# Recurrent layer with top-2 experts, then causal latent attention layer

A Trainium2 kernel in raw Bass, and a series of changes to it. Each change is traced through the code, then its result is given.

The kernel records its work as `Step` objects, each on one of five lanes (`sp`, `pe`, `act`, `dve`, `pool`), with an `after` list of steps it waits for and a `q.key` that ranks it. Layer 0 normalizes each of eight batches, routes tokens to two experts, scatters them into `Xs`, runs a state-space path per batch, and sends 39 tiles of 256 tokens through the experts before `combine` gathers the results from `Ys`. Layer 1 is written as generators per batch and head group: projections, row maxima, causal attention with a maximum row, and a tail. Buffers and PSUM banks come from `Ring` objects, where `take` returns the steps that last used a buffer and `give` names the steps the next taker waits for. Later buffers are laid over earlier ones, and their rings start with lists such as `moe_done` or `every` that hold the earlier users.

## The inputs

The reference program's inputs, by name, type and shape:

~~~text
L0_attn_x: float32 [8, 512, 128]
L0_attn_Wz: float32 [128, 128]
L0_attn_bz: float32 [128]
L0_attn_Wx: float32 [128, 128]
L0_attn_bx: float32 [128]
L0_attn_WB: float32 [128, 16]
L0_attn_bB: float32 [16]
L0_attn_WC: float32 [128, 16]
L0_attn_bC: float32 [16]
L0_attn_Wdt: float32 [128, 128]
L0_attn_bdt: float32 [128]
L0_attn_A_log: float32 [128, 16]
L0_attn_Wout: float32 [128, 128]
L0_attn_bout: float32 [128]
L0_ffn_router_w: float32 [8, 128]
L0_ffn_w1_w: float32 [8, 512, 128]
L0_ffn_w1_b: float32 [8, 512]
L0_ffn_w2_w: float32 [8, 128, 512]
L0_ffn_w2_b: float32 [8, 128]
L0_ffn_wg_w: float32 [8, 512, 128]
L0_ffn_wg_b: float32 [8, 512]
L1_attn_WQ: float32 [128, 128]
L1_attn_WK: float32 [128, 128]
L1_attn_WV: float32 [128, 128]
L1_ffn_w_ln1: float32 [128]
L1_ffn_Wq: float32 [128, 1024]
L1_ffn_Wkva: float32 [128, 48]
L1_ffn_Wkvb: float32 [16, 512]
L1_ffn_Wo: float32 [1024, 128]
L1_ffn_w_ln2: float32 [128]
L1_ffn_Wgate: float32 [128, 8]
L1_ffn_expert_bias: float32 [8]
L1_ffn_Wg: float32 [8, 128, 64]
L1_ffn_Wu: float32 [8, 128, 64]
L1_ffn_Wd: float32 [8, 64, 128]
L1_ffn_sWg: float32 [1, 128, 64]
L1_ffn_sWu: float32 [1, 128, 64]
L1_ffn_sWd: float32 [1, 64, 128]
~~~

## The kernel

This version passes the check below. Parts that the changes do not touch are left out, as marked.

~~~python
from contextlib import ExitStack
import numpy as np
import concourse.bass as bass
from concourse import mybir
ACT = mybir.ActivationFunctionType
ALU = mybir.AluOpType
AX = mybir.AxisListType
BF16 = mybir.dt.bfloat16
F32 = mybir.dt.float32
F32R = mybir.dt.float32r
I32 = mybir.dt.int32
U32 = mybir.dt.uint32
B, L, D, N = 8, 512, 128, 16
TB = L // 128
NT = B * TB
E0, F0 = 8, 512
TILE = 256
NTILE = 2 * B * L // TILE + E0 - 1
CLUMP = 3
WIDE = 28
KG, KS, KM, KM0 = 12.0, 33.0, 6.0, 20.0
FC = F0 // 128
H, DH, R, ROPE, NOPE = 16, 64, 16, 32, 32
E1, I1 = 8, 64
EPS = 1e-5
THETA = 100000.0
BIG = 1e30
TABLES = {ACT.Exp: ("exp",), ACT.Tanh: ("exp", "gelu"), ACT.Gelu: ("gelu",), ACT.Ln: ("ln",)}
SWITCH = 40.0
LAG = {"pe": 197.0, "dve": 130.0, "act": 152.0, "pool": 70.0, "sp": 2500.0}
TO = {"pe": 80.0, "dve": 0.0, "act": 0.0, "pool": 25.0, "sp": 0.0}
class Step:
    func = None
    def __init__(self, lane, emit, after, ns, key, sem, inc, lag):
        self.lane, self.emit, self.ns, self.key = lane, emit, ns, key
        self.after = [a for a in after if a is not None]
        self.sem, self.inc, self.lag, self.value = sem, inc, lag, None
class Queues:
    def __init__(self, sems):
        self.sems, self.steps, self.key = sems, [], 0.0
    def add(self, lane, emit, after=(), ns=100.0, sem=None, lag=None):
        lag = lag or LAG[lane]
        s = Step(lane, emit, after, ns, (self.key, len(self.steps)), sem or self.sems[lane], 16 if sem else 1, lag)
        self.steps.append(s)
        return s
# ... lines 46 to 98 left out
    def __init__(self, nc):
        self.nc, self.at = nc, -(-nc.sbuf_base // 64) * 64
# ... lines 101 to 108 left out
class Ring:
    def __init__(self, bufs, after=()):
        self.bufs, self.i, self.last = list(bufs), 0, [tuple(after)] * len(bufs)
    def take(self):
        k = self.i % len(self.bufs)
        self.i += 1
        free = self.last[k]
        assert free is not None, "taken before it was handed back"
        self.last[k] = None
        return self.bufs[k], list(free), k
    def give(self, k, *steps):
        assert self.last[k] is None
        self.last[k] = steps
def host_constants():
# ... lines 123 to 139 left out
    keys[0:32], keys[64:96] = np.tile(cos, (2, 1)), np.tile(sin, (2, 1))
    cos, sin = np.repeat(cos, 8, 0), np.repeat(sin, 8, 0)
    first = np.tile(8.0 - np.arange(8, dtype=np.float32), (128, 1))
    keep = np.ones((128, 8, NT), np.float32)
    keep[:, :, 0] = 0
    start = np.tile(TILE * np.arange(NTILE, dtype=np.float32), (128, 1))
# ... lines 146 to 155 left out
def col(width):
    out, at = {}, 0
    for name, n in width:
        out[name] = (at, at + n)
        at += n
    return out, at
CP, CP_N = col([("ident", 128), ("first", 8)])
CA, CA_N = col([("gather", 128), ("keep", 8 * NT), ("start", NTILE), ("spread", 1024)])
CQ, CQ_N = col([("cos", L), ("sin", L), ("keys", L), ("half", 512)])
CB, CB_N = col([("tri", 128), ("mask", L)])
WA, WA_N = col([("z", 128), ("x", 128), ("dt", 128), ("B", 128), ("C", 128), ("router", 8)])
WQ, WQ_N = col([("rope", 512), ("key", 128)])
WM, WM_N = col([("g", 640), ("u", 640), ("v", 128)])
BV, BV_N = col([("z", 1), ("x", 1), ("B", 1), ("C", 1), ("dt", 1), ("A", 16), ("ln1", 1), ("ln2", 1)])
WF, WF_N = col([("out", 128), ("bout", 128)])
WG, WG_N = col([("qT", 128), ("kT", 128), ("down", 640), ("ebias", 8)])
GN = F0 + FC
UN = 2 * F0 + FC + D
def host_layout(x):
# ... lines 175 to 179 left out
    out["wa"] = cat(g("L0_attn_Wz"), g("L0_attn_Wx"), g("L0_attn_Wdt"), np.tile(wB, (1, 8)), np.tile(wC, (1, 8)),
                    g("L0_ffn_router_w").T)
    rep = lambda v: np.tile(v, 8).reshape(128, 1)
# ... lines 183 to 188 left out
    row = lambda v: np.tile(v.reshape(1, -1), (128, 1))
# ... lines 190 to 212 left out
def recurrent_moe_block(nc, a, dbg=None):
# ... lines 214 to 216 left out
    sem = lambda name: ctx.enter_context(nc.semaphore(name))
    q = Queues({lane: sem("s_" + lane) for lane in ("sp", "pe", "act", "dve", "pool")})
    def cols(ap):
        n = 1
        for s in ap.shape[1:]:
            n *= s
        return n
    def act(out, in_, func, after=(), bias=None, scale=1.0):
        ns = 0.833 * cols(in_) + 90 + 90 * ((bias is not None) + (not isinstance(scale, float)))
        kw = {} if bias is None else {"bias": bias}
        s = q.add("act", lambda e: e.activation(out, in_, func, scale=scale, **kw), after, ns)
        s.func = func
        return s
    def tt(lane, out, x, y, op, after=()):
        ns = (cols(out) + 66) / 0.96 if lane == "dve" else 2.1 * cols(out) + 150
        return q.add(lane, lambda e: e.tensor_tensor(out, x, y, op), after, ns)
    def ts(lane, out, x, s1, s2, op0, op1=None, after=(), half=True):
        c = cols(out)
        ns = (c * (0.5 if half else 1) + 66 + 60 * (not isinstance(s1, float)) + 60 * isinstance(s2, bass.AP)) / 0.96 if lane == "dve" else 0.9 * c + 150
        kw = {} if op1 is None else {"op1": op1}
        return q.add(lane, lambda e: e.tensor_scalar(out, x, s1, s2, op0=op0, **kw), after, ns)
    def stt(out, x, s, y, op0, op1, after=()):
        return q.add("dve", lambda e: e.scalar_tensor_tensor(out, x, s, y, op0, op1), after, (cols(out) + 80) / 0.96)
    def copy(out, x, after=(), half=False):
        return q.add("dve", lambda e: e.tensor_copy(out, x), after, (cols(out) * (0.5 if half else 1) + 66) / 0.96)
    def reduce(out, x, op, after=()):
        return q.add("dve", lambda e: e.tensor_reduce(out, x, AX.X, op), after, (cols(x) + 66) / 0.96)
    def dma(out, in_, slot, after=(), ns=None, lag=2500.0):
        raw = lambda x: x.bitcast(F32) if x.dtype == F32R else x
        return q.add("sp", lambda e: e.dma_start(raw(out), raw(in_)), after, ns or 60.0, sem=slot, lag=lag)
    def memset(lane, ap, v, after=()):
        return q.add(lane, lambda e: e.memset(ap, v), after, 60 + cols(ap) * 0.8)
    def mm(parts, after=()):
        ns = 0.0
        for o, w, x, _, _ in parts:
            n = cols(x)
            if w.dtype == F32:
                ns += max(4 * n * 0.4167, 213) / (4 if w.shape[1] <= 32 and len(parts) % 4 == 0 else 1)
            elif w.dtype == F32R:
                ns += n * 0.4167 if n >= 256 else 213
            else:
                ns += max(n * 0.4167, 58)
        def emit(e):
            for o, w, x, start, stop in parts:
                i = e.matmul(o, w, x, start=start, stop=stop, skip_group_check=True)
            return i
        return q.add("pe", emit, after, ns)
    def transposes(parts, after=()):
        def emit(e):
            for o, x, i in parts:
                r = e.transpose(o, x, i)
            return r
        return q.add("pe", emit, after, 110.0 * len(parts))
    def f(t):
        return t.bitcast(F32)
    def split(hi, lo, src, after, lo_lane="pool", hi_lane="act", lo_after=()):
        h = act(hi, src, ACT.Copy, after) if hi_lane == "act" else copy(hi, src, after)
        l = tt(lo_lane, lo, src, f(hi), ALU.subtract, [h, *lo_after])
        return h, l
    def three(out, w, x):
        (wh, wl), (xh, xl) = w, x
        return [(out, wh, xh), (out, wh, xl), (out, wl, xh)]
    def group(parts):
        n = len(parts)
        return [(o, w, x, i == 0, i == n - 1) for i, (o, w, x) in enumerate(parts)]
    X = sb("X", [128, NT, D])
    XN = sb("XN", [128, NT, D])
# ... lines 284 to 336 left out
    yt_b = [(i, sb(f"yt{i}", [128, 2, 128])) for i in range(3)]
    place.at = region_w
    wq_h, wq_l = sb("wq_h", [128, WQ_N], F32R), sb("wq_l", [128, WQ_N], F32R)
    wl_h, wl_l = sb("wl_h", [128, H * R], F32R), sb("wl_l", [128, H * R], F32R)
# ... lines 341 to 347 left out
    ebias = sb("ebias", [128, 8])
    tail_w = place.at
    raw_w = sb("raw_w", [128, WM_N])
    raw_g = sb("raw_g", [128, WG_N])
    raw_n = sb("raw_n", [128, 1280])
    raw_h = sb("raw_h", [128, 512])
    raw_q = sb("raw_q", [128, WQ_N])
    end_raw, place.at = place.at, tail_w
    assert end_raw <= end_ssm
    yT_b = [(sb(f"yTh{i}", [128, L], F32R), sb(f"yTl{i}", [128, L], F32R)) for i in range(3)]
    pk_b = [sb(f"pk{i}", [128, L], F32R) for i in range(6)]
    rt_b = [sb(f"rt{i}", [128, L]) for i in range(5)]
    qg_b = [sb(f"qg{i}", [128, 8, L], F32R) for i in range(3)]
    KH_b = [sb(f"KH{i}", [128, L], F32R) for i in range(2)]
    KL_b = [sb(f"KL{i}", [128, L], F32R) for i in range(2)]
    v1_b = [sb(f"v1{i}", [128, TB, 132]) for i in range(2)]
    vl_b = [sb(f"vl{i}", [128, TB, 32]) for i in range(2)]
    pt_b = [sb(f"pt{i}", [128, L]) for i in range(5)]
    qm_b = [(sb(f"qmh{i}", [128, L], F32R), sb(f"qml{i}", [128, L], F32R)) for i in range(1)]
    nm_b = [(sb(f"nmx{i}", [128, 16]), sb(f"nmt{i}", [16, 128], F32R)) for i in range(3)]
    row_b = [sb(f"row{i}", [1, L], F32R) for i in range(2)]
    ones2 = sb("ones2", [1, 128], F32R)
    ysb_b = [sb(f"ysb{i}", [128, L]) for i in range(1)]
    yn_b = [sb(f"yn{i}", [128, TB, 128]) for i in range(1)]
    yf_b = [sb(f"yf{i}", [128, 2, L]) for i in range(1)]
    s1_b = [sb(f"s1{i}", [128, TB, D]) for i in range(2)]
    start_h = place.at
    hm_b = [sb(f"hm{i}", [128, L]) for i in range(5)]
    end_h, place.at = place.at, start_h
    gt_b = [(i, sb(f"gt{i}", [128, D])) for i in range(12)]
    mo_b = [sb("mo0", [128, TB, D])]
    th_b = [sb("th0", [128, TB, D])]
    assert place.at <= end_h
    place.at = end_h
    cT_b = [sb(f"cT{i}", [16, L], F32R) for i in range(1)]
    rc_b = [sb(f"rc{i}", [128, 16]) for i in range(4)]
    rt8_b = [tuple(sb(f"rt8{i}{j}", [128, 32]) for j in range(5)) + (sb(f"rs8{i}", [128, 12]),) for i in range(1)]
    ch_b = [(sb(f"ch{i}", [128, 64], F32R),) for i in range(2)]
    wkr = ve
    s_in = [sem(f"s_in{i}") for i in range(12)]
    xin = a["x"].rearrange("b (t p) d -> p b t d", p=128)
    xo = a["out"].rearrange("b (t p) d -> p b t d", p=128)
    ident = cp[:, CP["ident"][0]:CP["ident"][1]]
    CAc = lambda name, lo=0, hi=None: ca[:, CA[name][0] + lo:(CA[name][1] if hi is None else CA[name][0] + hi)]
    raw_wa, raw_sp, raw_cb = wu_b[0][1][:, :WA_N], wu_b[1][1][:, :1024], ge_b[-1][:, :, :].rearrange("p c n -> p (c n)")[:, :CB_N]
    in_x = [dma(X[:, TB * 4 * i:TB * 4 * (i + 1), :].rearrange("p (b t) d -> p b t d", b=4), xin[:, 4 * i:4 * i + 4], s_in[i]) for i in range(2)]
# ... lines 394 to 399 left out
    in_wf = dma(wf[:, :], a["wf"], s_in[8])
    wa_done = split(wa_h[:, :], wa_l[:, :], raw_wa, [in_wa], lo_lane="dve")
    rw_done = copy(rw[:, :], raw_wa[:, WA["router"][0]:WA["router"][1]], [in_wa])
    sp_done = copy(spread[:, :], raw_sp, [in_sp])
    cb_done = act(cb[:, :], raw_cb, ACT.Copy, [in_cb])
    BVc = lambda name, i=0: bv[:, BV[name][0] + i:BV[name][0] + i + 1]
    bz2 = small[:, 0:1]
# ... lines 407 to 417 left out
    W = lambda name: (wa_h[:, WA[name][0]:WA[name][1]], wa_l[:, WA[name][0]:WA[name][1]])
    ps = [ctx.enter_context(nc.psum_tensor(f"ps{i}", [128, 512], F32)) for i in range(8)]
# ... lines 420 to 425 left out
    Xs = nc.dram_tensor("sorted_x", (NTILE * TILE, D), F32, kind="Internal").ap()
    Ys = nc.dram_tensor("sorted_y", (NTILE * TILE, D), F32, kind="Internal").ap()
# ... lines 428 to 433 left out
    def layer_norm(b, dst, after, extra_after=()):
        st, free, k = stat.take()
        T = slice(TB * b, TB * (b + 1))
# ... lines 437 to 450 left out
    def transpose_split(src, b, after):
        p, pf, pk = misc.take()
        t = transposes([(p[:, 128 * i:128 * (i + 1)], src[:, TB * b + i, :], ident) for i in range(TB)], [*after, *pf, in_cp])
        (h, l), xf, xk = xnT.take()
        hi = act(h[:, :], p[:, :], ACT.Copy, [t, *xf])
        lo = tt("dve", l[:, :], p[:, :], f(h[:, :]), ALU.subtract, [hi, *xf])
        misc.give(pk, lo)
        return (h, l), [hi, lo], xk
    def project(w, x, after):
        p, pf, pk = misc.take()
        m = mm(group(three(p[:, :], w, (x[0][:, :], x[1][:, :]))), [*after, *pf])
        return p, m, pk
# ... lines 463 to 471 left out
    def ssm_front(b, x, after):
        stk_i, free, stk_k = stacks.take()
        i, stk = stk_i
        x_last = []
        p, m, pk = project(W("dt"), x, after)
        x_last.append(m)
        t1, f1, k1 = tmp.take()
        t2, f2, k2 = tmp.take()
        ab = act(t1[:, :], p[:, :], ACT.Abs, [m, *f1], bias=BVc("dt"))
        rl = act(t2[:, :], p[:, :], ACT.Relu, [m, *f2], bias=BVc("dt"))
        misc.give(pk, ab, rl)
        ex = act(t1[:, :], t1[:, :], ACT.Exp, [ab], scale=-1.0)
        ln = act(t1[:, :], t1[:, :], ACT.Ln, [ex, c_one], bias=one)
        dt = tt("pool", t1[:, :], t1[:, :], t2[:, :], ALU.add, [ln, rl])
        tmp.give(k2, dt)
        hv, hf, hk = halves.take()
        dh, dl = split(hv[0][:, :], hv[1][:, :], t1[:, :], [dt, *hf])
        p, m, pk = project(W("x"), x, after)
        x_last.append(m)
        t3, f3, k3 = tmp.take()
        u = stt(t3[:, :], p[:, :], BVc("x"), t1[:, :], ALU.add, ALU.mult, [m, dt, *f3])
        misc.give(pk, u)
        tmp.give(k1, dh, dl, u)
        uh, ul = split(hv[2][:, :], hv[3][:, :], t3[:, :], [u, *hf])
        tmp.give(k3, uh, ul)
        moves = []
        for j in range(4):
            s0, r0 = (0, 64 * (j % 2))
            hi, lo = hv[2 * (j // 2)], hv[2 * (j // 2) + 1]
            moves.append([dma(stk[j][0:64, :], hi[r0:r0 + 64, :], s_w[i][2 * j], [(dh, uh)[j // 2], *free]),
                          dma(stk[j][64:128, :], lo[r0:r0 + 64, :], s_w[i][2 * j + 1], [(dl, ul)[j // 2], *free])])
        halves.give(hk, *[m for pair in moves for m in pair])
        (Br, Cr), bf, bk = bc_ring.take()
        p, m, pk = project(W("B"), x, after)
        x_last.append(m)
        eB = act(Br[:, :], p[:, :], ACT.Identity, [m, *bf], bias=BVc("B"))
        misc.give(pk, eB)
        p, m, pk = project(W("C"), x, after)
        x_last.append(m)
        eC = act(Cr[:, :], p[:, :], ACT.Identity, [m, *bf], bias=BVc("C"))
        misc.give(pk, eC)
        thz, zf, zk = thz_ring.take()
        p, m, pk = project(W("z"), x, after)
        x_last.append(m)
        ez = act(thz[:, :], p[:, :], ACT.Tanh, [m, c_bz, *zf], bias=bz2, scale=0.5)
        misc.give(pk, ez)
        return x_last, dict(stk=stk, stk_k=stk_k, moves=moves, Br=Br, Cr=Cr, bk=bk, eB=eB, eC=eC, thz=thz, zk=zk, ez=ez)
    def ssm_groups(b, w):
# ... lines 520 to 561 left out
        mo = mm([(p[:, 128 * t:128 * (t + 1)], yz[:, 128 * t:128 * (t + 1)], wout[:, :], True, True) for t in range(TB)], [g1, c_wout, *pf])
        tmp.give(gk, mo)
        s = tt("dve", S0[:, TB * b:TB * (b + 1), :], p[:, :].rearrange("p (t d) -> p t d", t=TB),
               wf[:, WF["bout"][0]:WF["bout"][1]].unsqueeze(1).to_broadcast([128, TB, 128]), ALU.add, [mo, in_wf, *xn_free[b]])
        misc.give(pk, s)
        return s
    xn_done = []
    s0_done = []
    lg_done = []
    fronts = {}
    def norm_route(b):
        q.key = -1.0
        nd = layer_norm(b, XN, [in_x[b // 4]])
        xn_done.append(nd)
        p, pf, pk = r_ga.take()
        t = transposes([(p[:, 128 * i:128 * (i + 1)], XN[:, TB * b + i, :], ident) for i in range(TB)], [*nd, *pf, in_cp])
        x, xf, xk = tmp.take()
        e = act(x[:, :], p[:, :], ACT.Copy, [t, *xf])
        r_ga.give(pk, e)
        p, pf, pk = r_ga.take()
        m = mm([(p[:, 8 * t:8 * (t + 1)], x[:, 128 * t:128 * (t + 1)], rw[:, :], True, True) for t in range(TB)], [e, rw_done, *pf])
        tmp.give(xk, m)
        c = copy(logit[:, TB * b:TB * (b + 1), :], p[:, :8 * TB].rearrange("p (t e) -> p t e", t=TB), [m])
        r_ga.give(pk, c)
        lg_done.append(c)
    def front(b):
        q.key = KS * (b - 1) - 10
        x, xs, xk = transpose_split(XN, b, xn_done[b])
        xl, fronts[b] = ssm_front(b, x, [*xs, *wa_done])
        xnT.give(xk, *xl)
    def pick(lg, oh1, oh2, m1, m2, t, r, first, after, n, t2):
        bc = lambda v: v.unsqueeze(2).to_broadcast([128, n, 8])
        fb = first.unsqueeze(1).to_broadcast([128, n, 8])
        x = lg
        w = list(after)
        out = []
        for oh, m in ((oh1, m1), (oh2, m2)):
            a1 = reduce(m, x, ALU.max, w)
            a2 = tt("dve", t, x, bc(m), ALU.is_equal, [a1])
            a3 = tt("dve", t, t, fb, ALU.mult, [a2])
            a4 = reduce(r, t, ALU.max, [a3])
            a5 = tt("dve", oh, t, bc(r), ALU.is_equal, [a4])
            out += [a1, a5]
            if oh is oh1:
                x = t2
                w = [stt(x, oh, -BIG, lg, ALU.mult, ALU.add, [a5]), a5]
        return out
    def route():
        q.key = 0.0
        first = cp[:, CP["first"][0]:CP["first"][1]]
        done = pick(logit[:, :, :], oh[0][:, :, :], oh[1][:, :, :], mx[0][:, :], mx[1][:, :], pick_t[:, :, :], pick_r[:, :], first, [*lg_done, in_cp], NT, pick_t2[:, :, :])
        d = tt("dve", pick_t[:, :, :], logit[:, :, :], mx[0][:, :].unsqueeze(2).to_broadcast([128, NT, 8]), ALU.subtract, done)
        e = act(pick_t[:, :, :], pick_t[:, :, :], ACT.Exp, [d])
        s = reduce(pick_r[:, :], pick_t[:, :, :], ALU.add, [e])
# ... lines 616 to 656 left out
    def expert_weights(dst, src, slot, i, after):
        def load(e):
            r = e.value_load(texp_i[0:1, i:i + 1], min_val=0, max_val=E0 - 1)
            return e.dma_start(dst[:, :], src[bass.ds(r, 1), :, :].rearrange("e p n -> p (e n)"))
        return q.add("sp", load, after, 300.0, sem=slot, lag=4000.0)
    def moe_in(i, scattered, table):
        (k, wg), wf_, wr = wg_ring.take()
        lw = expert_weights(wg, a["weg"], s_wg[k], i, [table, *wf_])
        (xk_, xt), xf, xr = xt_ring.take()
        lx = dma(xt[:, :, :], Xs[TILE * i:TILE * (i + 1), :].rearrange("(j p) d -> p j d", p=128), s_xt[xk_], [*scattered, *xf])
        p, pf, pk = r_eo.take()
        t = transposes([(p[:, 128 * j:128 * (j + 1)], xt[:, j, :], ident) for j in range(2)], [lx, in_cp, *pf])
        xt_ring.give(xr, t)
        xT, tf, tk = xT_ring.take()
        cx = act(xT[:, :], p[:, 0:TILE], ACT.Copy, [t, *tf])
        r_eo.give(pk, cx)
        ge, ef, ek = ge_ring.take()
        evs, mms = [], []
        for c in range(0, FC, 2):
            pg, gf, gk = r_ga.take()
            m = mm([(pg[:, TILE * n:TILE * (n + 1)], wg[:, 128 * (c + n):128 * (c + n + 1)], xT[:, :], True, True) for n in range(2)], [lw, cx, *gf])
            mms.append(m)
            e = [act(ge[:, c + n, :], pg[:, TILE * n:TILE * (n + 1)], ACT.Identity, [m, *ef], bias=wg[:, F0 + c + n:F0 + c + n + 1]) for n in range(2)]
            r_ga.give(gk, *e)
            evs += e
        wg_ring.give(wr, *evs, *mms)
        return dict(xT=xT, tk=tk, ge=ge, ek=ek, evs=evs, mms=mms, cx=cx)
    def moe_out(i, st, table):
        (k, wu), uf, ur = wu_ring.take()
        lw = expert_weights(wu, a["weu"], s_wu[k], i, [table, *uf])
        xT, ge = st["xT"], st["ge"]
        hd, hf, hk = hd_ring.take()
        muls, mms = [], []
        for c in range(0, FC, 2):
            pa, af, ak = r_ga.take()
            m = mm([(pa[:, TILE * n:TILE * (n + 1)], wu[:, 128 * (c + n):128 * (c + n + 1)], xT[:, :], True, True) for n in range(2)], [lw, st["cx"], *af])
            mms.append(m)
            u = [stt(hd[:, c + n, :], pa[:, TILE * n:TILE * (n + 1)], wu[:, 2 * F0 + c + n:2 * F0 + c + n + 1], ge[:, c + n, :], ALU.add, ALU.mult, [m, st["gelu"], *hf]) for n in range(2)]
            r_ga.give(ak, *u)
            muls += u
        xT_ring.give(st["tk"], *st["mms"], *mms)
        ge_ring.give(st["ek"], *muls)
        p, pf, pk = r_eo.take()
        parts = []
        for j in range(2):
            parts += group([(p[:, 128 * j:128 * (j + 1)], hd[:, c, 128 * j:128 * (j + 1)], wu[:, F0 + 128 * c:F0 + 128 * (c + 1)]) for c in range(FC)])
        o = mm(parts, [*muls, *pf])
        hd_ring.give(hk, o)
        (yk_, yt), yf, yr = yt_ring.take()
        y = tt("dve", yt[:, :, :], p[:, 0:TILE].rearrange("p (j d) -> p j d", j=2),
               wu[:, 2 * F0 + FC:].unsqueeze(1).to_broadcast([128, 2, 128]), ALU.add, [o, *yf])
        r_eo.give(pk, y)
        wu_ring.give(ur, o, y, *muls, *mms)
        w = dma(Ys[TILE * i:TILE * (i + 1), :].rearrange("(j p) d -> p j d", p=128), yt[:, :, :], s_yt[yk_], [y])
        yt_ring.give(yr, w)
        return w
    def moe(scattered, table):
        nonlocal r_ga, r_eo
        tiles, written = [], []
        old_ga, old_eo = r_ga, r_eo
        def out(i):
            q.key = KM0 + KM + KM * i
            written.append(moe_out(i, tiles[i], table))
        for i in range(NTILE):
            if i == WIDE:
                r_ga = Ring([*r_ga.bufs, *ps[1:4]], s0_done)
                r_eo = Ring([*r_eo.bufs, ps[4]], s0_done)
                for old, new in ((old_ga, r_ga), (old_eo, r_eo)):
                    for k, last in enumerate(old.last):
                        new.last[k] = last
            q.key = KM0 + KM * i
            tiles.append(moe_in(i, scattered, table))
            if i % CLUMP == CLUMP - 1 or i == NTILE - 1:
                clump = tiles[i - i % CLUMP:]
                ready = [e for t in clump for e in t["evs"]]
                for t in clump:
                    g = t["ge"][:, :, :].rearrange("p c n -> p (c n)")
                    t["gelu"] = act(g, g, ACT.Gelu, ready)
            if i >= CLUMP:
                out(i - CLUMP)
        for i in range(NTILE - CLUMP, NTILE):
            out(i)
        return written
    s_gt = [sem(f"s_gt{i}") for i in range(12)]
    def combine(b, written, slots, gates, s_done):
        mo, mf, mk = mo_ring.take()
        th, hf, hk = th_ring.take()
        last = []
        for t in range(TB):
            n = TB * b + t
            got = []
            for i in range(2):
                (k, gt), gf, gk = gt_ring.take()
                g = q.add("pool", lambda e, i=i, n=n, gt=gt: e.indirect_dma_start(
                    out=gt[:, :], out_offset=None, in_=Ys[:, :],
                    in_offset=bass.IndirectOffsetOnAxis(ap=slot_u[i][:, n:n + 1], axis=0)), [*written, *slots, *gf], 1038.0, sem=s_gt[k], lag=2500.0)
                got.append((gt, g, gk))
            (g0, d0, k0), (g1, d1, k1) = got
            c = ts("dve", mo[:, t, :], g0[:, :], gate[0][:, n:n + 1], None, ALU.mult, after=[d0, *gates, *mf])
            d = stt(mo[:, t, :], g1[:, :], gate[1][:, n:n + 1], mo[:, t, :], ALU.mult, ALU.add, [c, d1])
            gt_ring.give(k0, c)
            gt_ring.give(k1, d)
            last.append(d)
        h = act(th[:, :, :], mo[:, :, :], ACT.Tanh, [*last, *hf], scale=0.5)
        T = slice(TB * b, TB * (b + 1))
        g = stt(mo[:, :, :], th[:, :, :], 1.0, mo[:, :, :], ALU.add, ALU.mult, [h])
        g2 = tt("dve", mo[:, :, :], mo[:, :, :], S0[:, T, :], ALU.mult, [g, s_done])
        g3 = stt(X[:, T, :], mo[:, :, :], 0.5, X[:, T, :], ALU.mult, ALU.add, [g2, *xn_done[b]])
        mo_ring.give(mk, g3)
        th_ring.give(hk, g)
        return g3
    for b in range(B):
        norm_route(b)
    slots, table, gates = route()
    s_sc = [sem(f"s_sc{i}") for i in range(4)]
    scattered, at_sem = [], {}
    xn_free = [[] for _ in range(B)]
    for n in range(NT):
        for i in range(2):
            k = (2 * n + i) % 4
            q.key = -5.0 + n
            sc = q.add("pool", lambda e, i=i, n=n: e.indirect_dma_start(
                out=Xs[:, :], out_offset=bass.IndirectOffsetOnAxis(ap=slot_u[i][:, n:n + 1], axis=0),
                in_=XN[:, n, :], in_offset=None), [c_zero, slots[i], *xn_done[n // TB], at_sem.get(k)], 1000.0, sem=s_sc[k], lag=2500.0)
            at_sem[k] = sc
            scattered.append(sc)
            xn_free[n // TB].append(sc)
    front(0)
    for b in range(B):
        if b + 1 < B:
            front(b + 1)
        q.key = KS * b + 1
        s0_done.append(ssm_groups(b, fronts[b]))
    written = moe(scattered[-4:], table)
    moe_done = [*written[-3:], *s0_done]
    gt_ring, mo_ring, th_ring = Ring(gt_b, moe_done), Ring(mo_b, moe_done), Ring(th_b, moe_done)
    x1_done = []
    for b in range(B):
        q.key = 300.0 if b < 1 else 400.0 + KG * b
        x1_done.append(combine(b, written[-3:], slots, gates, s0_done[b]))
    over = s0_done
    in_wm = dma(raw_w[:, :], a["wm"], sem("s_b0"), over)
    in_wq = dma(raw_q[:, :], a["wq"], sem("s_b1"), over)
    in_wg = dma(raw_g[:, :], a["wg"], sem("s_b2"), over)
    in_wn = dma(raw_n[:, :], a["wn"], sem("s_b3"), over)
    in_cq = dma(cq[:, :], a["cq"][:, :3 * L], sem("s_b4"), over)
    in_hf = dma(raw_h[:, :], a["cq"][:, 3 * L:], sem("s_b5"), over)
    mask = cb[:, CB["mask"][0]:CB["mask"][1]]
    q.key = 399.0
    n_gu = WM["v"][0]
    w1_ = ts("dve", raw_w[:, :n_gu], raw_w[:, :n_gu], BVc("ln2"), None, ALU.mult, after=[in_wm])
    wm_done = split(wm_h[:, :], wm_l[:, :], raw_w[:, :n_gu], [w1_], lo_lane="dve")
    wv_done = copy(wv[:, :], raw_w[:, n_gu:], [in_wm])
    w2_ = ts("dve", raw_q[:, :512], raw_q[:, :512], BVc("ln1"), 0.125, ALU.mult, ALU.mult, after=[in_wq])
    w3_ = ts("dve", raw_q[:, 512:], raw_q[:, 512:], BVc("ln1"), None, ALU.mult, after=[in_wq])
    k0 = 512
    w4_ = ts("dve", raw_q[:, k0 + 64:k0 + 80], raw_q[:, k0 + 64:k0 + 80], -1.0, None, ALU.mult, after=[w3_])
    wq_done = split(wq_h[:, :], wq_l[:, :], raw_q[:, :], [w2_, w3_, w4_], lo_lane="dve")
    p, pf, pk = misc.take()
    m = mm([(p[:, 64 * g:64 * (g + 1)], raw_n[:, 128 * g:128 * (g + 1)], raw_n[:, 512 + 64 * g:512 + 64 * (g + 1)], True, True) for g in range(4)], [in_wn, *pf])
    w5_ = ts("dve", raw_n[:, 0:256].rearrange("p (j r h) -> p j h r", j=2, r=R), p[:, 0:256].rearrange("p (j h r) -> p j h r", j=2, r=R), BVc("ln1"), 0.125, ALU.mult, ALU.mult, after=[m], half=False)
    wl_done = split(wl_h[:, :], wl_l[:, :], raw_n[:, 0:256], [w5_], lo_lane="dve")
    misc.give(pk, w5_)
    p, pf, pk = misc.take()
# ... lines 821 to 824 left out
    G = lambda name: raw_g[:, WG[name][0]:WG[name][1]]
    p, pf, pk = misc.take()
    m = mm([(p[:, 0:128], G("qT"), G("kT"), True, True)], [in_wg, *pf])
    w6_ = ts("dve", raw_g[:, 0:128], p[:, 0:128], float(D) ** -0.5, None, ALU.mult, after=[m], half=False)
    m1_done = split(m1_h[:, :], m1_l[:, :], raw_g[:, 0:128], [w6_], lo_lane="dve")
    misc.give(pk, w6_)
    dn_done = ts("dve", down[:, :, :], G("down").rearrange("p (i c) -> p i c", i=5), 0.5, None, ALU.mult, after=[in_wg])
    eb_done = copy(ebias[:, :], G("ebias"), [in_wg])
    hf_done = copy(half[:, :], raw_h[0:16, :], [in_hf])
    prep = [*wm_done, wv_done, *wq_done, *wl_done, wvo_done, *m1_done, dn_done, eb_done, hf_done, in_cq]
    every = [*moe_done, *prep]
    o2_done = memset("dve", f(ones2[:, :]), 1.0, every)
    kone, vone = [], []
    for i in range(2):
        kone.append(memset("dve", f(KH_b[i][96:97, :]), 1.0, every))
        vone.append(memset("dve", vl_b[i][:, :, 16:32], 1.0, every))
        vone.append(memset("dve", v1_b[i][:, :, 128:132], 1.0, every))
    R_ = lambda bufs: Ring(bufs, every)
    yT, pk_r, rt_r, qg_r = R_(yT_b), R_(pk_b), R_(rt_b), R_(list(enumerate(qg_b)))
    K_r, v_r, pt_r, qm_r = R_(list(enumerate(zip(KH_b, KL_b)))), R_(list(zip(v1_b, vl_b))), R_(pt_b), R_(qm_b)
    nm_r, row_r, ysb_r, yn_r, yf_r = R_(list(enumerate(nm_b))), R_(list(enumerate(row_b))), R_(ysb_b), R_(yn_b), R_(yf_b)
    s1_r, hm_r, cT_r, wk_r, rc_r, rt8_r, ch_r = R_(s1_b), R_(hm_b), R_(cT_b), rt_r, R_(rc_b), R_(rt8_b), R_(ch_b)
    hm_r.last = [(*every, *x1_done)] * 5
    misc = Ring(ps[0:3], every)
    sm_r = Ring(ps[3:5], every)
    st_r = Ring(ps[5:7], every)
    y_r = Ring(ps[7:8], every)
    s_qg = [[sem(f"s_qg{i}{j}") for j in range(6)] for i in range(4)]
    s_K = [[sem(f"s_K{i}{j}") for j in range(4)] for i in range(2)]
    s_nm = [sem(f"s_nm{i}") for i in range(3)]
    s_row = [sem(f"s_row{i}") for i in range(2)]
    def tsplit(src, b, after, whole=False):
        p, pf, pk = misc.take()
        t = transposes([(p[:, 128 * i:128 * (i + 1)], src[:, i, :], ident) for i in range(TB)], [*after, *pf, in_cp])
        (h, l), xf, xk = yT.take()
        if not whole:
            hi = act(h[:, :], p[:, :], ACT.Copy, [t, *xf])
            lo = tt("dve", l[:, :], p[:, :], f(h[:, :]), ALU.subtract, [hi, *xf])
            misc.give(pk, lo)
            return (h, l), [hi, lo], xk, t, None
        w, wf_, wk = rt_r.take()
        c = act(w[:, :], p[:, :], ACT.Copy, [t, *wf_])
        misc.give(pk, c)
        hi, lo = split(h[:, :], l[:, :], w[:, :], [c, *xf])
        xf = (w, c, wk)
        return (h, l), [hi, lo], xk, t, xf
    def proj(w, x, after):
        p, pf, pk = misc.take()
        m = mm(group(three(p[:, :], w, (x[0][:, :], x[1][:, :]))), [*after, *pf])
        return p, m, pk
    def head_part(b, st):
        T = slice(TB * b, TB * (b + 1))
        base = [x1_done[b], *prep, *xn_done[b]]
        nd = layer_norm(b, XN, base)
        st["xn"] = nd
        sc = wkr[:, TB * b:TB * (b + 1)]
        a1 = tt("dve", sc, rstd[:, T], rstd[:, T], ALU.mult, [*nd])
        a2 = tt("dve", sc, sc, mv[:, T, 1], ALU.mult, [a1])
        a3 = ts("dve", sc, sc, EPS, None, ALU.add, after=[a2])
        a4 = q.add("pool", lambda e: e.tensor_tensor(sc, sc, mhalf, ALU.pow), [a3, c_mh], 1000)
        xr, rf, rk = rt_r.take()
        xr = xr[:, :].rearrange("p (t d) -> p t d", t=TB)
        rs = [ts("dve", xr[:, t, :], XN[:, TB * b + t, :], wkr[:, TB * b + t:TB * b + t + 1], None, ALU.mult, after=[a4, nd[t], *rf]) for t in range(TB)]
        x, xs, xk, st["xt"], (xf, xfull, kf_) = tsplit(XN[:, T, :], b, nd, whole=True)
        st["rs"] = rs
        yield
        p, m, pk = proj((m1_h[:, :], m1_l[:, :]), x, [*xs, *m1_done])
        st["qmm"] = m
        (qh, ql), qf, qk = qm_r.take()
        e1 = act(qh[:, :], p[:, :], ACT.Copy, [m, *qf])
        e2 = tt("dve", ql[:, :], p[:, :], f(qh[:, :]), ALU.subtract, [e1, *qf])
        misc.give(pk, e2)
        st["qm"] = (qh, ql, [e1, e2], qk)
        yield
        (v1, vl), vf, vk = v_r.take()
        p, pf, pk = misc.take()
        m = mm([(p[:, 128 * t:128 * (t + 1)], xf[:, 128 * t:128 * (t + 1)], wv[:, :], True, True) for t in range(TB)], [xfull, wv_done, *pf])
        rt_r.give(kf_, m, *xs)
        ev = act(v1[:, :, 0:128], p[:, :].rearrange("p (t d) -> p t d", t=TB), ACT.Copy, [m, *vf, *vone])
        misc.give(pk, ev)
        st["x"] = (x, xs, xk)
        yield
        xr_x, rs_, rk_, tr, _ = tsplit(xr[:, :, :], b, rs)
        rt_r.give(rk, tr)
        st["xr"] = (xr_x, rs_, rk_)
        yield
        p, m, pk = proj((wq_h[:, 512:640], wq_l[:, 512:640]), xr_x, [*rs_, *wq_done])
        st["qlast"] = [m]
        (kh, kf, kk), (kl, kf2, kk2) = pk_r.take(), pk_r.take()
        t1, f1, k1 = rt_r.take()
        t2, f2, k2 = rt_r.take()
        c, s_ = cq[:, 2 * L:3 * L], cq[:, 2 * L:3 * L]
        b1 = tt("dve", t1[0:32, :], p[0:32, :], c[0:32, :], ALU.mult, [m, *f1])
# ... lines 918 to 920 left out
        misc.give(pk, b1, b2, b4)
        b5 = act(kh[0:64, :], t1[0:64, :], ACT.Copy, [b3, b4, *kf])
        b6 = tt("dve", kl[0:64, :], t1[0:64, :], f(kh[0:64, :]), ALU.subtract, [b5, *kf2])
        rt_r.give(k2, b3)
        (ki, (KH, KL)), Kf, Kk = K_r.take()
        kd = []
        for j, (dst, src, dep) in enumerate(((KH, kh, b5), (KL, kl, b6))):
# ... lines 928 to 940 left out
    def query_pair(b, st, j):
# ... lines 942 to 972 left out
        for i, (ph, pl, kh, kl, (dh, dl)) in enumerate(packs):
            for n, (src, dep, k) in enumerate(((ph, dh, kh), (pl, dl, kl))):
                r0 = 48 * n + 16 * i
                d = dma(qg[r0:r0 + 16, :, :], src[:, :], s_qg[gi][2 * i + n], [dep, *gf])
                pk_r.give(k, d, dl)
                ds.append(d)
        Qs[2 * b + j] = dict(qg=qg, loaded=ds, k=gk, free=gf, used=[], rows=[], norms=[])
        yield
    def max_bank(parts, out, w, after):
        p, pf, pk = sm_r.take()
        n = parts[0][1].shape[-1]
        m = mm([(p[:, n * i:n * (i + 1)], x, y, True, True) for i, (x, y) in enumerate(parts)], [*after, *pf])
        rs = [q.add("dve", lambda e, i=i: e.tensor_tensor_reduce(p[:, n * i:n * i + w], p[:, n * i:n * i + w], mask[:, L - w:L], -1.0, BIG, ALU.add, ALU.min, out[i]),
                    [m, cb_done], (w + 74) / 0.96) for i in range(len(parts))]
        sm_r.give(pk, *rs)
        return m, rs
    def causal_cut(t, heads, after):
        return q.add("pool", lambda e: e.affine_select(t, t, [[0, heads], [1, 128]] if heads > 1 else [[1, 128]], ALU.is_ge, 0.0, base=0, channel_multiplier=-1), after, 130 + 0.9 * 128 * heads)
    def maxima(b, st, Q, g4):
        KH, KL, kd, _ = st["K"]
        qg = Q["qg"]
        (ni, (nmx, nmt)), nf, nk = nm_r.take()
        rs = []
        need = [*Q["loaded"], *kd, *nf]
        for qb in range(TB):
            per = (2, 2, 1, 1)[qb]
            w = 128 * (qb + 1)
            for h0 in range(0, 4, per):
                hs = range(h0, h0 + per)
                m, r = max_bank([(qg[0:96, 4 * g4 + h, 128 * qb:128 * (qb + 1)], KH[0:96, 0:max(w, 256)]) for h in hs], [nmx[:, TB * h + qb:TB * h + qb + 1] for h in hs], w, need)
                rs += r
                Q["used"].append(m)
            yield
        c = finish_max(rs, nmx, nmt, 4)
        d = dma(qg[96:97, 4 * g4:4 * g4 + 4, :], nmt[:, :], s_nm[ni], [c, *Q["free"]])
        nm_r.give(nk, d)
        Q["rows"].append(d)
        yield
    def finish_max(rs, nmx, nmt, heads):
        n = TB * heads
        p, pf, pk = sm_r.take()
        t = transposes([(p[0:n, 0:128], nmx[:, 0:n], ident)], [*rs, *pf])
        c = act(nmt[0:n, :], p[0:n, 0:128], ACT.Copy, [t])
        sm_r.give(pk, c)
        return c
    def attend(b, st, Q, g4, rows):
        KH, KL, kd, _ = st["K"]
        qg = Q["qg"]
        v1, vl, ev, el, _ = st["v"]
        y, yf, yk = y_r.take()
        for kb in range(TB):
            per = (1, 1, 2, 4)[kb]
            w = L - 128 * kb
            tiles = {}
            for h0 in range(0, 4, per):
                p, pf, pk = st_r.take()
                view = p[:, 0:per * w].rearrange("p (h q) -> p h q", h=per)
                ks = slice(128 * kb, 128 * (kb + 1))
                hs = slice(4 * g4 + h0, 4 * g4 + h0 + per)
                m = mm([(view, KH[0:97, ks], qg[0:97, hs, 128 * kb:L], True, False),
                        (view, KL[0:96, ks], qg[0:96, hs, 128 * kb:L], False, True)], [*Q["loaded"], rows, *kd, *pf])
                Q["used"].append(m)
                pt, tf, tk = pt_r.take()
                e = act(pt[:, 0:per * w], p[:, 0:per * w], ACT.Exp, [m, *tf])
                st_r.give(pk, e)
                e = causal_cut(pt[:, 0:per * w].rearrange("p (h q) -> p h q", h=per)[:, :, 0:128], per, [e])
                for h in range(per):
                    tiles[h0 + h] = (pt[:, w * h:w * (h + 1)], e, tk)
            m = mm([(y[32 * h:32 * (h + 1), 128 * kb:L], vl[:, kb, :], tiles[h][0], kb == 0, kb == TB - 1) for h in range(4)],
                   [*(tiles[h][1] for h in range(4)), el, *vone, *yf])
            for tk in dict.fromkeys(tiles[h][2] for h in range(4)):
                pt_r.give(tk, m)
            yield
        ysb, sf, sk = ysb_r.take()
        e = act(ysb[:, :], y[:, :], ACT.Copy, [m, *sf])
        y_r.give(yk, e)
        yield
        p, pf, pk = misc.take()
        t = transposes([(p[:, 128 * i:128 * (i + 1)], ysb[:, 128 * i:128 * (i + 1)], ident) for i in range(TB)], [e, *pf])
        ysb_r.give(sk, t)
        if g4 == 0:
            st["yn"] = yn_r.take()
        yn, yfree, _ = st["yn"]
        pv = p[:, :].rearrange("p (q h r) -> p q h r", q=TB, h=4)
        rc, cf_, ck = rc_r.take()
        r = q.add("dve", lambda v: v.reciprocal(rc[:, :].rearrange("p (q h) -> p q h", q=TB), pv[:, :, :, 16]), [t, *cf_], 180)
        o = yn[:, :, 64 * g4:64 * (g4 + 1)].rearrange("p q (h r) -> p q h r", h=4)
        n = tt("dve", o, pv[:, :, :, 0:16], rc[:, :].rearrange("p (q h) -> p q h", q=TB).unsqueeze(3).to_broadcast([128, TB, 4, 16]), ALU.mult, [r, *yfree])
        misc.give(pk, n)
        rc_r.give(ck, n)
        Q["norms"].append(n)
        yield
# ... lines 1065 to 1133 left out
    def tail_part(b, st, single_out):
        T = slice(TB * b, TB * (b + 1))
# ... lines 1136 to 1251 left out
    def stage_a(i):
        b, j = divmod(i, 2)
        if j == 0:
            state[b] = {}
            yield from head_part(b, state[b])
        yield from query_pair(b, state[b], j)
        if j == 1:
            yT.give(state[b]["xr"][2], *state[b]["qlast"])
    def stage_b(i):
        b, j = divmod(i, 2)
        for g4 in range(2):
            yield from maxima(b, state[b], Qs[i], g4)
        if j == 0:
            yield from single(b, state[b])
# ... lines 1266 to 1306 left out
        def _(e):
            q.emit("pe", e)
        @block.scalar
        def _(e):
            q.emit("act", e)
        @block.vector
        def _(e):
            q.emit("dve", e)
        @block.gpsimd
        def _(e):
            q.emit("pool", e)
    ctx.close()
    return q
def kernel(**inputs):
# ... lines 1321 to 1324 left out
    args = {n: nc.dram_tensor(n, v.shape, mybir.dt.from_np(v.dtype), kind="ExternalInput").ap() for n, v in arrays.items()}
    args["out"] = nc.dram_tensor("out_0_dram", (B, L, D), F32, kind="ExternalOutput").ap()
# ... lines 1327 to 1330 left out
~~~

## The check

Each version is built for the chip and then run in the instruction-level simulator with its race detector on. The run must end, and the outputs must be finite and agree with the reference within bounds. A version can fail by a data race (a PSUM bank conflict among them), a semaphore race, a deadlock, NaN or inf, wrong values, a read of memory that it has not written, or a refusal by the build. The simulator fills memory that was never written with NaN and refuses most reads of bytes that still belong to an earlier tile.

## Change 1, to the kernel above

~~~diff
--- before.py
+++ after.py
@@ -17,8 +17,7 @@
 TILE = 256
 NTILE = 2 * B * L // TILE + E0 - 1
 CLUMP = 3
-WIDE = 28
-KG, KS, KM, KM0 = 12.0, 33.0, 6.0, 20.0
+KG, KS, KM, KM0 = 12.0, 33.0, 6.0, 60.0
 FC = F0 // 128
 H, DH, R, ROPE, NOPE = 16, 64, 16, 32, 32
 E1, I1 = 8, 64
@@ -711,19 +710,11 @@
         yt_ring.give(yr, w)
         return w
     def moe(scattered, table):
-        nonlocal r_ga, r_eo
         tiles, written = [], []
-        old_ga, old_eo = r_ga, r_eo
         def out(i):
             q.key = KM0 + KM + KM * i
             written.append(moe_out(i, tiles[i], table))
         for i in range(NTILE):
-            if i == WIDE:
-                r_ga = Ring([*r_ga.bufs, *ps[1:4]], s0_done)
-                r_eo = Ring([*r_eo.bufs, ps[4]], s0_done)
-                for old, new in ((old_ga, r_ga), (old_eo, r_eo)):
-                    for k, last in enumerate(old.last):
-                        new.last[k] = last
             q.key = KM0 + KM * i
             tiles.append(moe_in(i, scattered, table))
             if i % CLUMP == CLUMP - 1 or i == NTILE - 1:
@@ -1010,10 +1001,10 @@
         yield
     def finish_max(rs, nmx, nmt, heads):
         n = TB * heads
-        p, pf, pk = sm_r.take()
+        p, pf, pk = misc.take()
         t = transposes([(p[0:n, 0:128], nmx[:, 0:n], ident)], [*rs, *pf])
         c = act(nmt[0:n, :], p[0:n, 0:128], ACT.Copy, [t])
-        sm_r.give(pk, c)
+        misc.give(pk, c)
         return c
     def attend(b, st, Q, g4, rows):
         KH, KL, kd, _ = st["K"]
~~~

The change removes the `WIDE` step that enlarged `r_ga` and `r_eo` inside `moe`, raises `KM0` from 20 to 60, and makes `finish_max` take its bank from `misc` instead of `sm_r`. Two things are to be checked: whether each `misc` bank that `finish_max` takes is free of its earlier user's reads, and whether `r_ga` and `r_eo` stay correctly ordered across all `NTILE` tiles under the new keys.

`finish_max` calls `misc.take()`, one transpose, one copy and `misc.give(pk, c)` with no `yield` between them. The ring it finds is `misc = Ring(ps[0:3], every)`. The users shown hand a bank back on their last readers: `tsplit` on `lo`, which waits for `hi`, or on `c`; `attend` on `n`, which waits for `r`. That list returns as `pf` and stands in the transpose's `[*rs, *pf]`. The copy `c` is the only reader of `p[0:n, 0:128]`, so each bank is free when taken and held until read.

`NTILE` is 32 + 7 = 39 and `FC` is 4, so each `moe_in` and each `moe_out` takes `r_ga` twice and `r_eo` once. Matmuls wait for `*gf` or `*af`, and banks return on both `*e` or both `*u`; `r_eo` returns on `cx` or `y`. One `last` list per ring now serves all 39 tiles, without `ps[1:4]` and `ps[4]`.

`KM0` enters only `q.key`: both tile keys move by 40, and the last, 66 + 6 * 38 = 294, stays below `combine`'s 300. No `after` list changes with it, so every reuse keeps its wait.

Verdict: it passes the check.

Result: the version passed the check.

## Change 2, on top of change 1

~~~diff
--- before.py
+++ after.py
@@ -17,7 +17,7 @@
 TILE = 256
 NTILE = 2 * B * L // TILE + E0 - 1
 CLUMP = 3
-KG, KS, KM, KM0 = 12.0, 33.0, 6.0, 60.0
+KA, KB, KC = 400.0, 420.0, 440.0
 FC = F0 // 128
 H, DH, R, ROPE, NOPE = 16, 64, 16, 32, 32
 E1, I1 = 8, 64
@@ -357,6 +357,12 @@
     pk_b = [sb(f"pk{i}", [128, L], F32R) for i in range(6)]
     rt_b = [sb(f"rt{i}", [128, L]) for i in range(5)]
     qg_b = [sb(f"qg{i}", [128, 8, L], F32R) for i in range(3)]
+    end_q, place.at = place.at, place.at - 4 * 8 * L
+    gt_b = [(i, [sb(f"gt{i}{j}", [128, D]) for j in range(8)]) for i in range(2)]
+    mo_b = [sb(f"mo{i}", [128, TB, D]) for i in range(2)]
+    th_b = [sb(f"th{i}", [128, TB, D]) for i in range(2)]
+    assert place.at <= end_q
+    place.at = end_q
     KH_b = [sb(f"KH{i}", [128, L], F32R) for i in range(2)]
     KL_b = [sb(f"KL{i}", [128, L], F32R) for i in range(2)]
     v1_b = [sb(f"v1{i}", [128, TB, 132]) for i in range(2)]
@@ -370,14 +376,7 @@
     yn_b = [sb(f"yn{i}", [128, TB, 128]) for i in range(1)]
     yf_b = [sb(f"yf{i}", [128, 2, L]) for i in range(1)]
     s1_b = [sb(f"s1{i}", [128, TB, D]) for i in range(2)]
-    start_h = place.at
     hm_b = [sb(f"hm{i}", [128, L]) for i in range(5)]
-    end_h, place.at = place.at, start_h
-    gt_b = [(i, sb(f"gt{i}", [128, D])) for i in range(12)]
-    mo_b = [sb("mo0", [128, TB, D])]
-    th_b = [sb("th0", [128, TB, D])]
-    assert place.at <= end_h
-    place.at = end_h
     cT_b = [sb(f"cT{i}", [16, L], F32R) for i in range(1)]
     rc_b = [sb(f"rc{i}", [128, 16]) for i in range(4)]
     rt8_b = [tuple(sb(f"rt8{i}{j}", [128, 32]) for j in range(5)) + (sb(f"rs8{i}", [128, 12]),) for i in range(1)]
@@ -584,7 +583,7 @@
         r_ga.give(pk, c)
         lg_done.append(c)
     def front(b):
-        q.key = KS * (b - 1) - 10
+        q.key = 33.0 * (b - 1) - 10
         x, xs, xk = transpose_split(XN, b, xn_done[b])
         xl, fronts[b] = ssm_front(b, x, [*xs, *wa_done])
         xnT.give(xk, *xl)
@@ -712,10 +711,10 @@
     def moe(scattered, table):
         tiles, written = [], []
         def out(i):
-            q.key = KM0 + KM + KM * i
+            q.key = 66.0 + 6.0 * i
             written.append(moe_out(i, tiles[i], table))
         for i in range(NTILE):
-            q.key = KM0 + KM * i
+            q.key = 60.0 + 6.0 * i
             tiles.append(moe_in(i, scattered, table))
             if i % CLUMP == CLUMP - 1 or i == NTILE - 1:
                 clump = tiles[i - i % CLUMP:]
@@ -728,26 +727,23 @@
         for i in range(NTILE - CLUMP, NTILE):
             out(i)
         return written
-    s_gt = [sem(f"s_gt{i}") for i in range(12)]
+    s_gt = [sem(f"s_gt{i}") for i in range(16)]
     def combine(b, written, slots, gates, s_done):
+        (k, gt), gf, gk = gt_ring.take()
         mo, mf, mk = mo_ring.take()
         th, hf, hk = th_ring.take()
-        last = []
+        last, reads = [], []
         for t in range(TB):
             n = TB * b + t
             got = []
             for i in range(2):
-                (k, gt), gf, gk = gt_ring.take()
-                g = q.add("pool", lambda e, i=i, n=n, gt=gt: e.indirect_dma_start(
-                    out=gt[:, :], out_offset=None, in_=Ys[:, :],
-                    in_offset=bass.IndirectOffsetOnAxis(ap=slot_u[i][:, n:n + 1], axis=0)), [*written, *slots, *gf], 1038.0, sem=s_gt[k], lag=2500.0)
-                got.append((gt, g, gk))
-            (g0, d0, k0), (g1, d1, k1) = got
-            c = ts("dve", mo[:, t, :], g0[:, :], gate[0][:, n:n + 1], None, ALU.mult, after=[d0, *gates, *mf])
-            d = stt(mo[:, t, :], g1[:, :], gate[1][:, n:n + 1], mo[:, t, :], ALU.mult, ALU.add, [c, d1])
-            gt_ring.give(k0, c)
-            gt_ring.give(k1, d)
+                got.append(q.add("pool", lambda e, i=i, t=t, n=n: e.indirect_dma_start(
+                    out=gt[2 * t + i][:, :], out_offset=None, in_=Ys[:, :],
+                    in_offset=bass.IndirectOffsetOnAxis(ap=slot_u[i][:, n:n + 1], axis=0)), [*written, *slots, *gf], 1000.0, sem=s_gt[8 * k + 2 * t + i], lag=2500.0))
+            c = ts("dve", mo[:, t, :], gt[2 * t][:, :], gate[0][:, n:n + 1], None, ALU.mult, after=[got[0], *gates, *mf])
+            d = stt(mo[:, t, :], gt[2 * t + 1][:, :], gate[1][:, n:n + 1], mo[:, t, :], ALU.mult, ALU.add, [c, got[1]])
             last.append(d)
+        gt_ring.give(gk, *last)
         h = act(th[:, :, :], mo[:, :, :], ACT.Tanh, [*last, *hf], scale=0.5)
         T = slice(TB * b, TB * (b + 1))
         g = stt(mo[:, :, :], th[:, :, :], 1.0, mo[:, :, :], ALU.add, ALU.mult, [h])
@@ -776,14 +772,14 @@
     for b in range(B):
         if b + 1 < B:
             front(b + 1)
-        q.key = KS * b + 1
+        q.key = 33.0 * b + 1
         s0_done.append(ssm_groups(b, fronts[b]))
     written = moe(scattered[-4:], table)
     moe_done = [*written[-3:], *s0_done]
     gt_ring, mo_ring, th_ring = Ring(gt_b, moe_done), Ring(mo_b, moe_done), Ring(th_b, moe_done)
     x1_done = []
     for b in range(B):
-        q.key = 300.0 if b < 1 else 400.0 + KG * b
+        q.key = 300.0 + 20 * b
         x1_done.append(combine(b, written[-3:], slots, gates, s0_done[b]))
     over = s0_done
     in_wm = dma(raw_w[:, :], a["wm"], sem("s_b0"), over)
@@ -835,7 +831,7 @@
     K_r, v_r, pt_r, qm_r = R_(list(enumerate(zip(KH_b, KL_b)))), R_(list(zip(v1_b, vl_b))), R_(pt_b), R_(qm_b)
     nm_r, row_r, ysb_r, yn_r, yf_r = R_(list(enumerate(nm_b))), R_(list(enumerate(row_b))), R_(ysb_b), R_(yn_b), R_(yf_b)
     s1_r, hm_r, cT_r, wk_r, rc_r, rt8_r, ch_r = R_(s1_b), R_(hm_b), R_(cT_b), rt_r, R_(rc_b), R_(rt8_b), R_(ch_b)
-    hm_r.last = [(*every, *x1_done)] * 5
+    qg_r.last[2] = (*every, *x1_done)
     misc = Ring(ps[0:3], every)
     sm_r = Ring(ps[3:5], every)
     st_r = Ring(ps[5:7], every)
@@ -986,11 +982,11 @@
         rs = []
         need = [*Q["loaded"], *kd, *nf]
         for qb in range(TB):
-            per = (2, 2, 1, 1)[qb]
+            per = (4, 2, 1, 1)[qb]
             w = 128 * (qb + 1)
             for h0 in range(0, 4, per):
                 hs = range(h0, h0 + per)
-                m, r = max_bank([(qg[0:96, 4 * g4 + h, 128 * qb:128 * (qb + 1)], KH[0:96, 0:max(w, 256)]) for h in hs], [nmx[:, TB * h + qb:TB * h + qb + 1] for h in hs], w, need)
+                m, r = max_bank([(qg[0:96, 4 * g4 + h, 128 * qb:128 * (qb + 1)], KH[0:96, 0:w]) for h in hs], [nmx[:, TB * h + qb:TB * h + qb + 1] for h in hs], w, need)
                 rs += r
                 Q["used"].append(m)
             yield
~~~

The change lays `gt_b`, `mo_b` and `th_b` over the last `qg_b` buffer, gathers into eight buffers per slot, renumbers keys, and lets `maxima` batch four heads at `qb` 0. Two things are to be checked: whether the first use of `qg_r` slot 2 follows every `combine` access to the overlaid bytes, and whether the `KH[0:96, 0:w]` products fit one `sm_r` bank and cover what each reduction reads.

`4 * 8 * L` is 16384 bytes, one `qg` buffer. Sixteen `gt` buffers of 512 bytes and four `mo` and `th` buffers of 2048 bytes fill exactly that. The raw weights span under 19100 bytes from `tail_w`, while the overlay starts 67584 bytes past it, and the three `combine` rings still start on `moe_done`.

In `combine` the gathers feed `c` and `d`, `h` waits for `last`, and `g`, `g2`, `g3` follow in a chain, so `x1_done` closes every access of all eight batches. `qg_r.last[2] = (*every, *x1_done)` becomes `gf`, and both writers wait for it: `[dep, *gf]` and `[c, *Q["free"]]`. All `combine` steps are added before any query step, so none can wait on one. The first use follows the last access and closes no circle.

In `maxima`, `w` is 128, 256, 384, 512 and `per` is 4, 2, 1, 1, giving 512, 512, 384 and 512 columns of a 512-column fp32 bank. `n` now equals `w`, so the reduction over `n * i:n * i + w` reads exactly its own product. Each product is one matmul on its own columns. The Trainium skill's page on PSUM states that a first matmul clears bits, not data, so the neighbours survive.

Verdict: it passes the check.

Result: the version passed the check.

## Change 3, to the kernel above

~~~diff
--- before.py
+++ after.py
@@ -1010,10 +1010,10 @@
         yield
     def finish_max(rs, nmx, nmt, heads):
         n = TB * heads
-        p, pf, pk = sm_r.take()
+        p, pf, pk = misc.take()
         t = transposes([(p[0:n, 0:128], nmx[:, 0:n], ident)], [*rs, *pf])
         c = act(nmt[0:n, :], p[0:n, 0:128], ACT.Copy, [t])
-        sm_r.give(pk, c)
+        misc.give(pk, c)
         return c
     def attend(b, st, Q, g4, rows):
         KH, KL, kd, _ = st["K"]
~~~

The change makes `finish_max` take the bank for its transpose from `misc` and hand it back there, where it used `sm_r` before. Two things are to be checked: whether each `misc` bank is handed back by its earlier user before `finish_max` takes it and is held until the copy into `nmt` ends, and whether `sm_r` still orders each `max_bank` matmul after the reductions that last used its bank.

Inside `finish_max` the sequence is `misc.take()`, a transpose with `[*rs, *pf]`, a copy `c` after `[t]`, and `misc.give(pk, c)`. No `yield` lies between, so no other generator can take from `misc` meanwhile, and `Ring.take` asserts that the bank was handed back. `pf` holds the earlier user's closing readers: `e2` after `e1` for the `m1` projection, `n` after `r` in `attend`, `lo` or `c` in `tsplit`. The transpose writes 16 partitions by 128 columns for four heads, and only `c` reads them. The next PE write to that bank waits for `c`, so the bank is free at the start and held until `nmt` is filled.

`sm_r` holds `ps[3:5]`, disjoint from `ps[0:3]` of `misc`. One `maxima` call makes 2 + 2 + 4 + 4 = 12 `max_bank` calls. Each passes `*pf` to its matmul and ends with `sm_r.give(pk, *rs)`, one reduction per head in the bank. The products take 2 * 256, 2 * 256, 384 and 512 columns, at most one bank.

With `finish_max` gone from that ring, each matmul in these calls still waits for all the steps its bank was last handed back on.

Verdict: it passes the check.

Result: the version passed the check.

## Change 4, on top of change 2

~~~diff
--- before.py
+++ after.py
@@ -844,16 +844,14 @@
         p, pf, pk = misc.take()
         t = transposes([(p[:, 128 * i:128 * (i + 1)], src[:, i, :], ident) for i in range(TB)], [*after, *pf, in_cp])
         (h, l), xf, xk = yT.take()
-        if not whole:
-            hi = act(h[:, :], p[:, :], ACT.Copy, [t, *xf])
-            lo = tt("dve", l[:, :], p[:, :], f(h[:, :]), ALU.subtract, [hi, *xf])
-            misc.give(pk, lo)
-            return (h, l), [hi, lo], xk, t, None
-        w, wf_, wk = rt_r.take()
-        c = act(w[:, :], p[:, :], ACT.Copy, [t, *wf_])
-        misc.give(pk, c)
-        hi, lo = split(h[:, :], l[:, :], w[:, :], [c, *xf])
-        xf = (w, c, wk)
+        hi = act(h[:, :], p[:, :], ACT.Copy, [t, *xf])
+        lo = tt("dve", l[:, :], p[:, :], f(h[:, :]), ALU.subtract, [hi, *xf])
+        xf = None
+        if whole:
+            w, wf_, wk = rt_r.take()
+            c = act(w[:, :], p[:, :], ACT.Copy, [t, *wf_])
+            xf = (w, c, wk)
+        misc.give(pk, lo, xf and xf[1])
         return (h, l), [hi, lo], xk, t, xf
     def proj(w, x, after):
         p, pf, pk = misc.take()
@@ -886,7 +884,7 @@
         (v1, vl), vf, vk = v_r.take()
         p, pf, pk = misc.take()
         m = mm([(p[:, 128 * t:128 * (t + 1)], xf[:, 128 * t:128 * (t + 1)], wv[:, :], True, True) for t in range(TB)], [xfull, wv_done, *pf])
-        rt_r.give(kf_, m, *xs)
+        rt_r.give(kf_, m)
         ev = act(v1[:, :, 0:128], p[:, :].rearrange("p (t d) -> p t d", t=TB), ACT.Copy, [m, *vf, *vone])
         misc.give(pk, ev)
         st["x"] = (x, xs, xk)
@@ -982,11 +980,11 @@
         rs = []
         need = [*Q["loaded"], *kd, *nf]
         for qb in range(TB):
-            per = (4, 2, 1, 1)[qb]
+            per = (2, 2, 1, 1)[qb]
             w = 128 * (qb + 1)
             for h0 in range(0, 4, per):
                 hs = range(h0, h0 + per)
-                m, r = max_bank([(qg[0:96, 4 * g4 + h, 128 * qb:128 * (qb + 1)], KH[0:96, 0:w]) for h in hs], [nmx[:, TB * h + qb:TB * h + qb + 1] for h in hs], w, need)
+                m, r = max_bank([(qg[0:96, 4 * g4 + h, 128 * qb:128 * (qb + 1)], KH[0:96, 0:max(w, 256)]) for h in hs], [nmx[:, TB * h + qb:TB * h + qb + 1] for h in hs], w, need)
                 rs += r
                 Q["used"].append(m)
             yield
~~~

The change makes `tsplit` always compute `hi` and `lo` from `p`, copies `p` to `w` only when `whole`, frees `kf_` on `m` alone, and restores two-head batches in `maxima`. Two things are to be checked: whether `misc.give(pk, lo, xf and xf[1])` covers every reader of `p` and tolerates `None`, and whether `m` is the last reader of `w` before `rt_r` reuses it.

`misc.give(pk, lo, xf and xf[1])` stores `lo` and, when `whole`, `c`. `lo` waits for `hi`, so all three readers of `p` stand before the next taker. Otherwise the entry is `None`, which `Step` drops by `[a for a in after if a is not None]`. `w` is now written by `c` and read only by the `wv` matmul `m`, because `hi` and `lo` read `p`; handing `kf_` back on `m` is complete. In `maxima`, 2 * 256 columns fit a bank. These places hold.

What remains is the order among the readers of `p` when `whole=True`. `hi` and `c` are ACT reads of `p[:, :]`, and `lo` is a DVE read of the same bank. `lo` waits for `[hi, *xf]`, where `xf` still comes from `yT.take()`. `c` waits for `[t, *wf_]`. Neither list names the other step.

Once `hi` ends, DVE may start `lo` while ACT reads the bank for `c`, each over 512 fp32 columns and 128 partitions. The Trainium skill's page on PSUM counts a ScalarE read with a VectorE read of one bank and quadrant as a collision that corrupts data. The hand-back binds only the next taker, so this pair races.

Verdict: it fails with a data race.

Result: the version failed with a data race.

~~~text
PsumBankConflict: PSUM bank conflict (core 0): DVE READ(ps0) and the earlier Activation READ(ps0) both use PSUM bank 0, partitions 0-31, and nothing orders them: the earlier instruction is Activation instruction #503 and engine DVE is only synchronized with Activation instructions through #502. Two engines may not access one 2048-byte PSUM bank within the same 32-partition quadrant at the same time, reads included and whether or not their bytes overlap (here partitions 0-127 on Activation and 0-127 on DVE): the bank is one single-ported RAM per partition and the hardware does not arbitrate. On trn2 the NEFF runs to completion and NRT reports TRAINIUM_NC_ERROR_TYPE_PSUM_COLLISION (NRT_EXEC_COMPLETED_WITH_ERR, code 1004), a colliding read can return corrupted data and a colliding Activation or DVE write is mostly dropped; measured for every pairing of a PE write, an Activation read or write and a DVE read or write in one block, clean across quadrants and across banks. Order the two with a semaphore wait, or put them on different banks. (neuron-cc's scheduler fences such pairs, in a pass concourse does not run; Tile serializes the accesses to each PSUM bank.)
[cut]
~~~
